# Moving the feed-forward weight preparation (high/low splits, transposes, up-bias) into the last attention super-block, with the SBUF layout rearranged for it

A Trainium2 kernel in raw Bass, reviewed for correctness before it was run.

## The reference

~~~python
import numpy as np
import jax
import jax.numpy as jnp
def _softmax(x, axis=-1):
    return jax.nn.softmax(x, axis=axis)
def _gelu(x):
    return jax.nn.gelu(x, approximate=True)
def _silu(x):
    return jax.nn.silu(x)
def _sigmoid(x):
    return jax.nn.sigmoid(x)
def _layernorm(x, axis=-1, eps=1e-05):
    m = jnp.mean(x, axis=axis, keepdims=True)
    v = jnp.var(x, axis=axis, keepdims=True)
    return (x - m) / jnp.sqrt(v + eps)
def _scatter_add(tgt, idx, src, axis=0):
    return tgt.at[idx].add(src)
def _segment_sum(src, seg, n):
    return jax.ops.segment_sum(src, seg, n)
kernel_name = 'mk_prb_d1_jaxref_r4_5739b7'
def setup_inputs(seed: int=0):
    np.random.seed(seed)
    _w = jnp.asarray
    def _L0_attn_setup():
        import jax, jax.numpy as jnp
        import numpy as np
        NUM_HEADS = 16
        key = jax.random.key(seed)
        k1, k2, k3 = jax.random.split(key, 3)
        B, D, N = (2, 512, 256)
        x = jax.random.normal(k1, (B, D, N), dtype=jnp.float32)
        W_qkv = jax.random.normal(k2, (N, 3 * N), dtype=jnp.float32) * (1.0 / np.sqrt(N))
        b_qkv = jax.random.normal(k3, (3 * N,), dtype=jnp.float32) * 0.01
        return {'x': x, 'W_qkv': W_qkv, 'b_qkv': b_qkv}
    _L0_attn_in = _L0_attn_setup()
    def _L0_ffn_setup():
        import jax, jax.numpy as jnp
        import numpy as np
        D_MODEL = 256
        EXPANSION = 4
        D_HIDDEN = D_MODEL * EXPANSION
        NUM_STAGES = int(np.log2(D_HIDDEN))
        def butterfly(y, weights, dim):
            lead = y.shape[:-1]
            for stage in range(weights.shape[0]):
                s = 2 ** stage
                nb = dim // (2 * s)
                yr = y.reshape(*lead, nb, 2, s)
                a = yr[..., 0, :]
                b = yr[..., 1, :]
                w = weights[stage].reshape(nb, s, 2, 2)
                na = w[..., 0, 0] * a + w[..., 0, 1] * b
                nb2 = w[..., 1, 0] * a + w[..., 1, 1] * b
                y = jnp.stack([na, nb2], axis=-2).reshape(*lead, dim)
            return y
        key = jax.random.key(seed)
        ks = jax.random.split(key, 6)
        B, S = (4, 512)
        x = jax.random.normal(ks[0], (B, S, D_MODEL), jnp.float32)
        W_exp = jax.random.normal(ks[1], (D_MODEL, D_HIDDEN), jnp.float32) * 0.02
        b_exp = jnp.zeros((D_HIDDEN,), jnp.float32)
        up_weights = jax.random.normal(ks[2], (NUM_STAGES, D_HIDDEN // 2, 2, 2), jnp.float32) * 0.02
        up_bias = jnp.zeros((D_HIDDEN,), jnp.float32)
        down_weights = jax.random.normal(ks[3], (NUM_STAGES, D_HIDDEN // 2, 2, 2), jnp.float32) * 0.02
        W_con = jax.random.normal(ks[4], (D_HIDDEN, D_MODEL), jnp.float32) * 0.02
        b_con = jnp.zeros((D_MODEL,), jnp.float32)
        down_bias = jnp.zeros((D_MODEL,), jnp.float32)
        return dict(x=x, W_exp=W_exp, b_exp=b_exp, up_weights=up_weights, up_bias=up_bias, down_weights=down_weights, W_con=W_con, b_con=b_con, down_bias=down_bias)
    _L0_ffn_in = _L0_ffn_setup()
    _d = {'L0_attn_x': _L0_attn_in['x'], 'L0_attn_W_qkv': _L0_attn_in['W_qkv'], 'L0_attn_b_qkv': _L0_attn_in['b_qkv'], 'L0_ffn_W_exp': _L0_ffn_in['W_exp'], 'L0_ffn_b_exp': _L0_ffn_in['b_exp'], 'L0_ffn_up_weights': _L0_ffn_in['up_weights'], 'L0_ffn_up_bias': _L0_ffn_in['up_bias'], 'L0_ffn_down_weights': _L0_ffn_in['down_weights'], 'L0_ffn_W_con': _L0_ffn_in['W_con'], 'L0_ffn_b_con': _L0_ffn_in['b_con'], 'L0_ffn_down_bias': _L0_ffn_in['down_bias']}
    _x0 = _d['L0_attn_x']
    _d['L0_attn_x'] = jax.random.normal(jax.random.fold_in(jax.random.key(seed), 1), (2, 4096, 256), dtype=_x0.dtype)
    del _x0
    return _d
def reference(L0_attn_x, L0_attn_W_qkv, L0_attn_b_qkv, L0_ffn_W_exp, L0_ffn_b_exp, L0_ffn_up_weights, L0_ffn_up_bias, L0_ffn_down_weights, L0_ffn_W_con, L0_ffn_b_con, L0_ffn_down_bias):
    def _L0_attn_ref(x, W_qkv, b_qkv):
        import jax, jax.numpy as jnp
        import numpy as np
        NUM_HEADS = 16
        B, D, N = x.shape
        H = NUM_HEADS
        p = N // H
        qkv = (x @ W_qkv + b_qkv).reshape(B, D, 3, H, p).transpose(2, 0, 3, 1, 4)
        q, k, v = (qkv[0], qkv[1], qkv[2])
        scores = jax.nn.softmax(jnp.einsum('bhip,bhjp->bhij', q, k), axis=-1)
        out = jnp.einsum('bhij,bhjp->bhip', scores, v)
        return out.reshape(B, D, N)
    def _L0_ffn_ref(x, W_exp, b_exp, up_weights, up_bias, down_weights, W_con, b_con, down_bias):
        import jax, jax.numpy as jnp
        import numpy as np
        D_MODEL = 256
        EXPANSION = 4
        D_HIDDEN = D_MODEL * EXPANSION
        NUM_STAGES = int(np.log2(D_HIDDEN))
        def butterfly(y, weights, dim):
            lead = y.shape[:-1]
            for stage in range(weights.shape[0]):
                s = 2 ** stage
                nb = dim // (2 * s)
                yr = y.reshape(*lead, nb, 2, s)
                a = yr[..., 0, :]
                b = yr[..., 1, :]
                w = weights[stage].reshape(nb, s, 2, 2)
                na = w[..., 0, 0] * a + w[..., 0, 1] * b
                nb2 = w[..., 1, 0] * a + w[..., 1, 1] * b
                y = jnp.stack([na, nb2], axis=-2).reshape(*lead, dim)
            return y
        h = jnp.einsum('bsd,dh->bsh', x, W_exp) + b_exp
        h = butterfly(h, up_weights, D_HIDDEN)
        h = jax.nn.gelu(h + up_bias, approximate=False)
        h = butterfly(h, down_weights, D_HIDDEN)
        y = jnp.einsum('bsh,hd->bsd', h, W_con) + b_con
        return y + down_bias
    x = L0_attn_x
    xn = _layernorm(x, axis=-1)
    x = x + _L0_attn_ref(xn, L0_attn_W_qkv, L0_attn_b_qkv) + _L0_ffn_ref(xn, L0_ffn_W_exp, L0_ffn_b_exp, L0_ffn_up_weights, L0_ffn_up_bias, L0_ffn_down_weights, L0_ffn_W_con, L0_ffn_b_con, L0_ffn_down_bias)
    return x
_drawn_inputs = setup_inputs
def setup_inputs(seed=0):
    import zlib
    import numpy as np
    out = dict(_drawn_inputs(seed))
    spreads = {'L0_ffn_b_exp': (0.0, 0.1),
     'L0_ffn_up_bias': (0.0, 0.1),
     'L0_ffn_b_con': (0.0, 0.1),
     'L0_ffn_down_bias': (0.0, 0.1)}
    factors = {'L0_attn_b_qkv': 4.322}
    for name, (base, spread) in spreads.items():
        noise = np.random.default_rng([zlib.crc32(name.encode()), seed]).standard_normal(out[name].shape)
        drawn = base * np.exp(spread * noise) if base else spread * noise
        out[name] = jnp.asarray(drawn.astype(out[name].dtype))
    for name, factor in factors.items():
        out[name] = (out[name] * factor).astype(out[name].dtype)
    return out
~~~

## The kernel before

This version passed the check below.

Parts that the change does not touch are left out, as marked.

~~~python
from contextlib import ExitStack
from itertools import accumulate
import concourse.bass as bass
from concourse import mybir
F32 = mybir.dt.float32
BF16 = mybir.dt.bfloat16
F32R = mybir.dt.float32r
ALU = mybir.AluOpType
ACT = mybir.ActivationFunctionType
AX_X = mybir.AxisListType.X
P = 128
BANK = 512
EPS = 1e-5
HEADS = 16
class Chain:
    def __init__(self, engine, sem, done=0):
        self.engine, self.sem, self.done = engine, sem, done
    def __call__(self, instruction):
        self.done = self.done + 1
        instruction.then_inc(self.sem, 1)
        self.engine.wait_ge(self.sem, self.done)
def attention_and_butterfly_ffn(nc, x, w_qkv, b_qk_columns, b_v, w_exp, b_exp, up_planes, up_bias_columns, down_planes,
                                w_con_t, b_con, down_bias, out):
    B, N, D = x.shape
    HD = D // HEADS
    KD = D // P
    TILES = B * N // P
    CT = BANK // P
    CHUNKS = TILES // CT
    HID = w_exp.shape[1]
    HT = HID // P
    STAGES = up_planes.shape[0]
    PAIRS = HID // 2
    QB = 2048
    SUPER = B * N * HEADS // QB
    QG = QB // BANK
    QT = QB // P
    KT = N // P
    PARTS = 2
    ROWS = 3 * HD
    VW = 32
    MAX_PARTS = 2
    HALF_N = N // 2
    HALF_P = P // 2
    UNITS = KT // 2
    EXPS = QG * KT
    PIECES = N // BANK
    TILES_ALL = SUPER * QT
    UNITS_ALL = SUPER * UNITS
    TURN_TILE = 2
    AHEAD = QT + 5
    COLUMNS = PIECES - 1
    PAIRS_OF_TILE = PIECES // 2
    PAIRED = QT + TURN_TILE
    WEIGHT_OPS = 36
    LOWEST = -3.4e38
    q_dram = nc.dram_tensor("q_parts", [PARTS, B * D, N], F32, kind="Internal").ap()
    k_dram = nc.dram_tensor("k_parts", [PARTS, B * D, N], F32, kind="Internal").ap()
    diff_dram = nc.dram_tensor("k_difference_parts", [PARTS, B * D, BANK], F32, kind="Internal").ap()
    v_dram = nc.dram_tensor("v_columns", [B * HEADS, P, KT, HD], F32, kind="Internal").ap()
    xnt_dram = nc.dram_tensor("xn_transposed", [P, KD, B * N], F32, kind="Internal").ap()
    x_tiles = x.rearrange("b (t p) d -> p (b t) d", p=P)
    out_tiles = out.rearrange("b (t p) d -> p (b t) d", p=P)
    with ExitStack() as ctx:
        before_ffn = ctx.enter_context(ExitStack())
        def sb(name, shape, dt=F32, until=ctx):
            return until.enter_context(nc.sbuf_tensor(name, shape, dt))
        def sem(name):
            return ctx.enter_context(nc.semaphore(name))
        psum = ctx.enter_context(nc.psum_tensor("psum", [P, 8, BANK], F32))
        y = sb("y", [P, TILES, D])
        ident = sb("ident", [P, P])
        ident_bf = sb("ident_bf", [P, P], BF16)
        one = sb("one", [1, 2])
        warm = sb("warm", [1, 2])
        w_up = sb("w_up", [P, 3, HID])
        w_down_t = sb("w_down_t", [P, KD, HID])
        planes = sb("planes", [P, 2, 4, PAIRS], until=before_ffn)
        fold = sb("fold", [P, 3, PAIRS], until=before_ffn)
        q_rows = [sb("q_rows0", [P, QB], F32R, until=before_ffn)]
        k_rows = [sb("k_rows0", [P, HALF_N], F32R, until=before_ffn)]
        k_diff = [sb("k_diff0", [P, BANK], F32R, until=before_ffn)]
        prepare = ctx.enter_context(ExitStack())
        def row(vector, n=P):
            return vector.rearrange("(a d) -> a d", a=1).to_broadcast([n, vector.shape[0]])
        wqkv = sb("wqkv", [P, KD, 3 * D], until=prepare)
        bqk = sb("bqk", [P, 2 * KD], until=prepare)
        bv = sb("bv", [P, D], until=prepare)
        btail = sb("btail", [P, 2, D], until=prepare)
        stats = sb("stats", [P, 2 * CT, 6], until=prepare)
# ... lines 91 to 103 left out
        LOADS, K_LOADS = 4, 6
# ... lines 105 to 111 left out
        def load_k(sp, head, slot):
            rows = bass.ds(HD * head, HD)
            for half in range(2):
                for first, count in ((0, 2), (2, 1)):
                    src = k_dram[0:count, rows, HALF_N * half:HALF_N * half + HALF_N]
                    lower = HALF_P * half + HD * first
                    sp.dma_start(k_rows[slot][lower:lower + HD * count, :].bitcast(F32), src).then_inc(s_k[slot], 16)
            for first, count in ((0, 2), (2, 1)):
                lower = HALF_P + HD * first
# ... lines 121 to 153 left out
        IN_ROW = CHUNKS // B
        DIFF_FROM, DIFF_TO = IN_ROW - 2, IN_ROW - 1
        with nc.Block() as block:
            @block.gpsimd
            def _(pool):
                nc.gpsimd.memset(ident[:, :], 0.0).then_inc(s_ident, 1)
                nc.gpsimd.memset(ident_bf[:, :], 0.0).then_inc(s_ident, 1)
                nc.gpsimd.memset(one[:, :], 1.0).then_inc(s_ident, 1)
                nc.gpsimd.memset(eps[:, :], EPS).then_inc(s_ident, 1)
                pool.wait_ge(s_ident, 4)
# ... lines 164 to 167 left out
                pool.wait_ge(s_w, 16 * 5)
                nc.gpsimd.tensor_tensor(btail[:, 0, :], btail[:, 0, :], btail[:, 1, :], ALU.add).then_inc(s_res, 1)
                pool.wait_ge(s_res, 1)
                tail_bias = btail[:, 0, :].unsqueeze(1).to_broadcast([P, CT, D])
# ... lines 172 to 257 left out
            def _(dve):
# ... lines 259 to 270 left out
                def normalise(c, p, again=True):
# ... lines 272 to 276 left out
                    for t in range(CT):
                        nc.vector.tensor_scalar(xn[:, CT * p + t, :], x_tile(c, t), mv[:, CT * p + t, 0:1],
                                                rstd[:, p, t:t + 1], ALU.subtract, ALU.mult).then_inc(s_xn, 1)
                for c in range(2):
                    moments(c, 0, c, again=False)
# ... lines 282 to 284 left out
                def low_part(c, m):
                    dve.wait_ge(s_high, 2 * KD * c + m + 1)
                    high = in_chunk_order(m, parts[:, PARTS * m, :].bitcast(F32))
                    nc.vector.scalar_tensor_tensor(in_chunk_order(m, parts[:, PARTS * m + 1, :]), from_chunk(m),
                                                   bqk[:, m:m + 1], high, ALU.add, ALU.subtract).then_inc(s_parts, 1)
                def step(c, i, p, before, left):
                    if left > 2:
# ... lines 292 to 297 left out
                    for m in range(KD, 2 * KD):
# ... lines 299 to 302 left out
                        if of_row == DIFF_TO:
                            dve.wait_ge(s_high, 2 * KD * c + m + 1)
                            dve.wait_ge(s_kept, KD * b + k + 1)
                            nc.vector.tensor_tensor(k_kept[:, k, :], k_kept[:, k, :], ps_qk[:, m, :], ALU.subtract).then_inc(s_diff, 1)
                        low_part(c, m)
                    if of_row == DIFF_TO:
                        for k in range(KD):
                            dve.wait_ge(s_diff_high, KD * b + k + 1)
                            nc.vector.tensor_tensor(diff_parts[:, PARTS * k + 1, :], k_kept[:, k, :],
                                                    diff_parts[:, PARTS * k, :].bitcast(F32), ALU.subtract).then_inc(s_diff_low, 1)
                    if before > 1:
                        dve.wait_ge(s_v_out[p], 16 * i)
# ... lines 315 to 322 left out
            def _(pe):
                def transposes(c, p, first=False):
# ... lines 325 to 327 left out
                    for k in range(KD):
                        for t in range(CT):
                            last = nc.tensor.transpose(ps_xt[:, k, P * t:P * t + P],
                                                       xn[:, CT * p + t, P * k:P * k + P], ident[:, :])
                    last.then_inc(s_xt_ps, 1)
                pe.wait_ge(s_ident, 6)
                transposes(0, 0, first=True)
                pe.wait_ge(s_w, 16 * 5)
                def step(c, i, p, before, left):
# ... lines 337 to 339 left out
                    for m in range(2 * KD):
                        if m == KD and left > 1:
                            transposes(c + 1, 1 - p)
                        for k in range(KD):
                            last = nc.tensor.matmul(ps_qk[:, m, :], wqkv[:, k, P * m:P * m + P],
                                                    xnt[:, KD * p + k, :], start=(k == 0), stop=(k == KD - 1))
                        last.then_inc(s_qk_ps, 1)
                    if before:
                        pe.wait_ge(s_v, 2 * c)
                    for t in range(CT):
                        for k in range(KD):
                            last = nc.tensor.matmul(ps_v[:, t // 2, (t % 2) * D:(t % 2) * D + D],
                                                    xnt[:, KD * p + k, P * t:P * t + P],
                                                    wqkv[:, k, 2 * D:3 * D], start=(k == 0), stop=(k == KD - 1))
                        if t % 2:
                            last.then_inc(s_v_ps, 1)
                chunk_loop(step)
        prepare.close()
        probs = sb("probs", [P, 4, QG * BANK], until=before_ffn)
        v_cols = sb("v_cols", [P, 2 * KT, VW], until=before_ffn)
        q_rows += [sb(f"q_rows{n}", [P, QB], F32R, until=before_ffn) for n in range(1, 4)]
        k_rows += [sb("k_rows1", [P, HALF_N], F32R, until=before_ffn)]
        k_diff += [sb("k_diff1", [P, BANK], F32R, until=before_ffn)]
        o_t = sb("o_t", [P, QT, VW], until=before_ffn)
        maxima = sb("maxima", [P, 2, QT * COLUMNS], until=before_ffn)
        neg_max = sb("neg_max", [P, QT], until=before_ffn)
        neg_parts = sb("neg_parts", [P, MAX_PARTS * QT], BF16, until=before_ffn)
        neg_rows = sb("neg_rows", [MAX_PARTS * QT, P], F32R, until=before_ffn)
        recip = sb("recip", [P, QT], until=before_ffn)
        spill = sb("spill", [P, 2, BANK], until=before_ffn)
# ... lines 370 to 373 left out
        PIECE = [(1, 0), (1, 1), (0, 0), (1, 2), (0, 1), (0, 2), (1, 3), (0, 3)]
        DIFFERENCE, MERGED = 3, 6
        SCORE = [(r // 2 % 2, 2 * (r // 4) + r % 2) for r in range(2 * QG)]
        LAST_OF_HALF = [max(r for r in range(2 * QG) if SCORE[r][0] == h) for h in range(2)]
# ... lines 378 to 386 left out
        PAIR = [(1, 0), (0, 0), (1, 1), (0, 1)]
# ... lines 388 to 419 left out
        s_exp = sem("exps_done")
        s_pv = sem("probs_used")
        s_o_free = sem("sums_transposed")
        s_recip = sem("sums_inverted")
        s_evac = sem("sums_added")
        s_plane = [sem(f"planes_loaded{n}") for n in range(2)]
        s_wld = sem("ffn_weights_loaded")
        s_fold = sem("pool_chain")
        FIN = 3
        def wait_for_stores(engine):
            for m in range(2 * KD):
                engine.wait_ge(s_parts_out[m], 16 * CHUNKS)
            for p in range(2):
                engine.wait_ge(s_v_out[p], 16 * CHUNKS // 2)
                engine.wait_ge(s_xt_out[p], 16 * CHUNKS // 2)
        with nc.Block() as block:
            @block.gpsimd
            def _(pool):
                wait_for_stores(pool)
# ... lines 439 to 443 left out
                chain(nc.gpsimd.memset(w_up[:, 2, :], 0.0))
                pool.dma_start(w_up[:, 0:KD, :], w_exp.rearrange("(k p) n -> p k n", p=P)).then_inc(s_wld, 16)
                pool.dma_start(w_up[0:1, 2, :], row(b_exp, 1)).then_inc(s_wld, 16)
                pool.dma_start(w_down_t[:, :, :], w_con_t.rearrange("(k p) n -> p k n", p=P)).then_inc(s_wld, 16)
                turns = [(w_up, 3, up_planes, s) for s in range(STAGES)]
                turns += [(w_down_t, KD, down_planes, s) for s in reversed(range(STAGES))]
                rows_of_turns = [(n, r) for n, turn in enumerate(turns) for r in range(turn[1])]
                mult, add = ALU.mult, ALU.add
                def load_planes(n):
                    _, _, src, s = turns[n]
                    flat = src[s].rearrange("a b k -> (a b k)")
                    pool.dma_start(planes[:, n % 2, :, :].rearrange("p a k -> p (a k)"), row(flat)).then_inc(s_plane[n % 2], 16)
                def fold_weights(k):
                    n, r = rows_of_turns[k // 6]
# ... lines 458 to 486 left out
                def scale_and_add(s):
# ... lines 488 to 490 left out
                    dst = y[:, s:s + 1, :].rearrange("p o (t d) -> p (o t) d", d=HD)
                    nc.gpsimd.tensor_tensor(dst, dst, dims, ALU.add).then_inc(s_evac, 1)
                load_planes(0)
                for s in range(SUPER):
                    for k in range(WEIGHT_OPS * s, min(WEIGHT_OPS * s + WEIGHT_OPS, 6 * len(rows_of_turns))):
                        fold_weights(k)
                    scale_and_add(s)
                pool.wait_ge(s_evac, SUPER)
            @block.sync
            def _(sp):
# ... lines 501 to 503 left out
                def place_neg(m):
                    sp.wait_ge(s_region_free, vector_uses[use_of["neg", m]])
                    for lower in (0, HALF_P):
                        dst = q_rows[m % 4][lower + ROWS:lower + ROWS + MAX_PARTS, :].bitcast(F32)
# ... lines 508 to 522 left out
                    if more:
                        load_q(sp, head, s % 2, (s + 2) % 4)
                    if more and s % 2 == 0:
                        load_k(sp, head, head % 2)
                        if s > 0:
                            sp.wait_ge(s_pv, KT * s)
                        load_v(head, head % 2)
                    if s + 1 < SUPER:
                        place_neg(s + 1)
                sp.wait_ge(s_neg_in, 2 * 16 * SUPER)
                sp.wait_ge(s_ones_in, 16 * 4)
                for n in range(4):
                    sp.wait_ge(s_q[n], 16 * LOADS * SUPER // 4)
                for n in range(2):
                    sp.wait_ge(s_k[n], 16 * K_LOADS * SUPER // 4)
                    sp.wait_ge(s_vc[n], 16 * SUPER // 4)
            @block.scalar
            def _(act):
                def exp(u, r):
                    half, g = SCORE[r]
                    if g == 0 and u >= 2:
                        act.wait_ge(s_pv, 2 * (u - 2) + half + 1)
                    act.wait_ge(s_score, 2 * QG * u + r + 1)
                    nc.scalar.activation(probs[:, 2 * (u % 2) + half, BANK * g:BANK * g + BANK],
                                         ps_s[:, r % 4, :], ACT.Exp).then_inc(s_exp, 1)
# ... lines 548 to 554 left out
                def rectify_pair(n, i):
                    nth = PAIRS_OF_TILE * n + i
                    act.wait_ge(s_diff_ps, nth + 1)
                    if nth >= QG:
                        act.wait_ge(s_region_free, vector_uses[use_of[(nth - QG) // PAIRS_OF_TILE, "second",
                                                                      (nth - QG) % PAIRS_OF_TILE]])
                    nc.scalar.activation(probs[:, 3, BANK * (nth % QG):BANK * (nth % QG) + BANK],
                                         region(use_of[n, "apart", i]), ACT.Relu).then_inc(s_spilled, 1)
                def rectify(n):
                    act.wait_ge(s_diff_ps, spilled(n))
                    if n >= PAIRED + 2:
                        act.wait_ge(s_region_free, vector_uses[use_of[n - 2, MERGED]])
                    nc.scalar.activation(spill[:, n % 2, :], region(use_of[n, DIFFERENCE]), ACT.Relu).then_inc(s_spilled, 1)
                minus_k()
                for n in range(PAIRED):
# ... lines 570 to 589 left out
            def _(dve):
                def reduce_piece(n, j):
# ... lines 592 to 594 left out
                    if j == MERGED:
                        dve.wait_ge(s_spilled, spilled(n))
                        dve.wait_ge(s_region, vector_uses[use])
                        nc.vector.tensor_tensor_reduce(merged[:, :], region(use), spill[:, n % 2, :], 1.0, LOWEST,
                                                       ALU.add, ALU.max, accum_out=largest).then_inc(s_region_free, 1)
                    else:
                        dve.wait_ge(s_region, vector_uses[use])
                        nc.vector.tensor_reduce(largest, region(use), axis=AX_X, op=ALU.max).then_inc(s_region_free, 1)
                def reduce_pair(n, i):
                    use, nth = use_of[n, "second", i], PAIRS_OF_TILE * n + i
                    column = COLUMNS * (n % QT) + i
                    dve.wait_ge(s_spilled, nth + 1)
                    dve.wait_ge(s_region, vector_uses[use])
                    largest_of_pair = probs[:, 2, BANK * (nth % QG):BANK * (nth % QG) + BANK // 2].bitcast(BF16)
                    nc.vector.tensor_tensor_reduce(largest_of_pair, region(use), probs[:, 3, BANK * (nth % QG):BANK * (nth % QG) + BANK],
                                                   1.0, LOWEST, ALU.add, ALU.max,
                                                   accum_out=maxima[:, n // QT % 2, column:column + 1]).then_inc(s_region_free, 1)
                def negate(m):
                    dve.wait_ge(s_region_free, vector_uses[use_of[(QT - 1, "second", PAIRS_OF_TILE - 1) if m == 0 else
                                                                  (QT * m + QT - 1, PIECES - 1)]])
                    nc.vector.tensor_reduce(neg_max[:, :], maxima[:, m % 2, :].rearrange("p (t r) -> p t r", t=QT),
                                            axis=AX_X, op=ALU.max, negate=True).then_inc(s_fin, 1)
                def high_part(m):
                    dve.wait_ge(s_fin, FIN * m + 1)
                    nc.vector.tensor_copy(neg_parts[:, 0:QT], neg_max[:, :]).then_inc(s_fin, 1)
                def low_part(m):
                    dve.wait_ge(s_fin, FIN * m + 2)
                    nc.vector.tensor_tensor(neg_parts[:, QT:2 * QT], neg_max[:, :], neg_parts[:, 0:QT],
                                            ALU.subtract).then_inc(s_fin, 1)
                def copy_rows(m):
                    use = use_of["neg", m]
                    if m > 0:
                        dve.wait_ge(s_neg_in, 2 * 16 * m)
                    dve.wait_ge(s_region, vector_uses[use])
                    turned = region(use)[0:MAX_PARTS * QT, 0:P // 2].bitcast(BF16)
                    nc.vector.tensor_copy(neg_rows[:, :], turned).then_inc(s_region_free, 1)
                def turn(s):
                    dve.wait_ge(s_pv, KT * s + KT)
                    if s > 0:
                        dve.wait_ge(s_evac, s)
                    nc.vector.transpose(o_t[:, :, :].rearrange("p t v -> p (t v)"), ps_o).then_inc(s_o_free, 1)
                def invert(s):
                    dve.wait_ge(s_o_free, s + 1)
                    nc.vector.reciprocal(recip[:, :], o_t[:, :, HD]).then_inc(s_recip, 1)
                nc.vector.memset(maxima[:, :, :], LOWEST).then_inc(s_lowest, 1)
                dve.wait_ge(s_lowest, 1)
                for n in range(TILES_ALL + AHEAD + 1):
                    m, t = divmod(n, QT)
                    s, u = divmod(n - AHEAD, QT)
                    if m > 0 and t == TURN_TILE and m <= SUPER:
                        copy_rows(m - 1)
                    for j in range(PIECES):
                        if n < PAIRED:
                            if j % 2 == 0:
# ... lines 649 to 651 left out
                        if 0 < m <= SUPER and t == 1:
                            if j == 1:
                                negate(m - 1)
                            if j == 2:
                                high_part(m - 1)
                            if j == 4:
                                low_part(m - 1)
                        if s > 0 and u == 0 and j == 1:
                            invert(s - 1)
                    if s >= 0 and u == QT - 1:
                        turn(s)
            @block.tensor
            def _(pe):
                def free_region(use):
                    before = use_before[use]
                    if before is not None and by_vector[before]:
                        pe.wait_ge(s_region_free, vector_uses[before])
                    if before is not None and by_scalar[before]:
                        pe.wait_ge(s_spilled, scalar_uses[before])
                def pairs(n, i):
# ... lines 672 to 674 left out
                    for what, keys, second in (("apart", k_rows[0], 0), ("apart", k_rows[1], 1), ("second", k_rows[0], 1)):
                        for pair in (i, i + 1):
# ... lines 677 to 683 left out
                            if what == "second":
                                last.then_inc(s_region, 1)
                            elif keys is k_rows[1]:
                                last.then_inc(s_diff_ps, 1)
                def piece(n, j):
                    if j == DIFFERENCE:
# ... lines 690 to 703 left out
                def neg_to_rows(m):
# ... lines 705 to 707 left out
                    turned = region(use)[0:MAX_PARTS * QT, 0:P // 2].bitcast(BF16)
                    nc.tensor.transpose(turned, neg_parts[:, :], ident_bf[:, :]).then_inc(s_region, 1)
                def score(u, r):
                    if u >= UNITS_ALL:
# ... lines 712 to 719 left out
                    nc.tensor.matmul(ps_s[:, r % 4, :], k_rows[s // 2 % 2][lower:lower + ROWS + MAX_PARTS, key:key + P],
                                     q_rows[s % 4][lower:lower + ROWS + MAX_PARTS, BANK * g:BANK * g + BANK],
                                     start=True, stop=True).then_inc(s_score, 1)
                def sums(u, half):
                    s, at = divmod(u, UNITS)
                    head = s // 2
                    if at == 0 and half == 0:
                        if s > 0:
                            pe.wait_ge(s_o_free, s)
                        pe.wait_ge(s_vc[head % 2], 16 * (head // 2 + 1))
                    pe.wait_ge(s_exp, 2 * QG * u + LAST_OF_HALF[half] + 1)
                    for g in range(QG):
                        last = nc.tensor.matmul(ps_o[VW * g:VW * g + VW, :], v_cols[:, KT * (head % 2) + UNITS * half + at, :],
                                                probs[:, 2 * (u % 2) + half, BANK * g:BANK * g + BANK],
                                                start=(at == 0 and half == 0), stop=(at == UNITS - 1 and half == 1))
                    last.then_inc(s_pv, 1)
                pe.wait_ge(s_k[0], 16 * K_LOADS)
                pe.wait_ge(s_minus, 2)
                for n in range(PAIRED):
                    for i in range(0, PAIRS_OF_TILE, 2):
                        pairs(n, i)
                piece(PAIRED - 1, DIFFERENCE)
                for n in range(PAIRED, AHEAD):
                    if n == QT + TURN_TILE:
                        neg_to_rows(0)
                    for j in range(PIECES):
                        piece(n, j)
                    if n == AHEAD - 2:
                        pe.wait_ge(s_ones_in, 16 * 4)
                        pe.wait_ge(s_region_free, PAIRS_OF_TILE * PAIRED)
                        pe.wait_ge(s_spilled, PAIRS_OF_TILE * PAIRED)
                        for r in range(QG):
# ... lines 752 to 768 left out
                    piece(n, 4)
                    score(u + 1, 4)
                    score(u + 1, 5)
                    piece(n, 5)
                    score(u + 1, 6)
                    score(u + 1, 7)
                    piece(n, 6)
                    piece(n, 7)
                    sums(u, 1)
        before_ffn.close()
        xnt2 = sb("xnt2", [P, 2 * KD, BANK])
        xn_high = sb("xn_high", [P, 2 * KD, BANK], F32R)
        xn_low = sb("xn_low", [P, 2 * KD, BANK], F32R)
        gelus = sb("gelus", [P, 2, BANK])
        hidden_high = sb("hidden_high", [P, HT, BANK], F32R)
        hidden_low = sb("hidden_low", [P, HT, BANK], F32R)
        w_up_high = sb("w_up_high", [P, KD, HID], F32R)
        w_up_low = sb("w_up_low", [P, KD, HID], F32R)
        w_down_high = sb("w_down_high", [P, HT, D], F32R)
        w_down_low = sb("w_down_low", [P, HT, D], F32R)
        bias_up = sb("bias_up", [P, 2, HT])
        ps_h = psum[:, 0:4, :]
        ps_d = psum[:, 4:8, :]
        s_bup = sem("up_bias_loaded")
        s_wt_ps = sem("w_down_transposed")
        s_wt_high = sem("w_down_high_parts")
        s_wt = sem("w_down_split")
        s_wu_high = sem("w_up_high_parts")
        s_wu = sem("w_up_split")
        s_xp_high = sem("xn_high_parts")
        s_xp = sem("xn_split")
        s_bias_ps = sem("bias_row_turned")
        s_bias = sem("bias_added")
        s_xnt2 = [sem(f"xn_transposed_loaded{n}") for n in range(2)]
        s_h_ps = sem("hidden_multiplied")
        s_h = sem("gelu_done")
        s_h_high = sem("hidden_high_parts")
        s_h_low = sem("hidden_split")
        s_d_ps = sem("down_multiplied")
        s_d = sem("down_added")
        s_out = sem("out_stored")
        def ffn_loop(engine, step):
            for p in range(2):
                step(p, 0, p, p == 0)
            with engine.Fori(1, CHUNKS // 2) as i:
                for p in range(2):
                    step(2 * i + p, i, p, False)
        with nc.Block() as block:
            @block.sync
            def _(sp):
                sp.dma_start(bias_up[:, 0, :], up_bias_columns).then_inc(s_bup, 16)
                def load(c, p):
                    sp.dma_start(xnt2[:, KD * p:KD * p + KD, :], xnt_dram[:, :, bass.ds(BANK * c, BANK)]).then_inc(s_xnt2[p], 16)
                load(0, 0)
                load(1, 1)
                def step(c, p, more=True):
                    if more:
                        sp.wait_ge(s_xp, c + 1)
                        load(c + 2, p)
                    sp.wait_ge(s_d, c + 1)
# ... lines 829 to 831 left out
                    for p in range(2):
                        step(2 * i + p, p)
                for p in range(2):
                    step(CHUNKS - 2 + p, p, more=False)
                sp.wait_ge(s_out, 16 * CHUNKS)
                for p in range(2):
                    sp.wait_ge(s_xnt2[p], 16 * CHUNKS // 2)
            @block.tensor
            def _(pe):
                for m in range(HT):
                    if m == 4:
                        for n in range(HT):
                            last = nc.tensor.matmul(ps_d[:, 0, n:n + 1], w_up[0:1, 2, P * n:P * n + P], one[0:1, 0:1],
                                                    start=True, stop=True)
                        last.then_inc(s_bias_ps, 1)
                    if m >= 4:
                        pe.wait_ge(s_wt, m - 3)
                    for k in range(KD):
                        last = nc.tensor.transpose(ps_h[:, m % 4, P * k:P * k + P],
                                                   w_down_t[:, k, P * m:P * m + P], ident[:, :])
                    last.then_inc(s_wt_ps, 1)
                pe.wait_ge(s_wt, HT)
                pe.wait_ge(s_wu, KD)
                pe.wait_ge(s_bias, 1)
                def up(c, i, p, first):
                    pe.wait_ge(s_xp, c + 1)
                    for m in range(HT):
                        if m >= 4:
                            pe.wait_ge(s_h, HT * c + m - 3)
                        elif not first:
                            pe.wait_ge(s_h, HT * c)
                        passes = [(w, x, k) for k in range(KD)
                                  for w, x in ((w_up_high, xn_high), (w_up_low, xn_high), (w_up_high, xn_low))]
                        for n, (w, x, k) in enumerate(passes):
                            last = nc.tensor.matmul(ps_h[:, m % 4, :], w[:, k, P * m:P * m + P], x[:, KD * p + k, :],
                                                    start=(n == 0), stop=(n == len(passes) - 1))
                        last.then_inc(s_h_ps, 1)
                def down(c, p, first):
                    if not first:
                        pe.wait_ge(s_d, c)
                    for m in range(HT):
                        pe.wait_ge(s_h_low, HT * c + m + 1)
                        for t in range(CT):
                            for n, (h, w) in enumerate(((hidden_high, w_down_high), (hidden_low, w_down_high),
                                                        (hidden_high, w_down_low))):
                                last = nc.tensor.matmul(ps_d[:, t, 0:D], h[:, m, P * t:P * t + P], w[:, m, :],
                                                        start=(m == 0 and n == 0), stop=(m == HT - 1 and n == 2))
                    last.then_inc(s_d_ps, 1)
                def step(c, i, p, first):
                    up(c, i, p, first)
                    down(c, p, first)
                ffn_loop(pe, step)
            @block.scalar
            def _(act):
                for k in range(KD):
                    nc.scalar.copy(w_up_high[:, k, :], w_up[:, k, :]).then_inc(s_wu_high, 1)
                nc.scalar.activation(warm[0:1, 1:2], one[0:1, 0:1], ACT.Gelu)
                act.wait_ge(s_bias, 1)
                def step(c, i, p, first):
                    for m in range(HT):
                        act.wait_ge(s_h_ps, HT * c + m + 1)
                        if not first or m >= 2:
                            act.wait_ge(s_h_low, HT * c + m - 1)
                        nc.scalar.activation(gelus[:, m % 2, :], ps_h[:, m % 4, :], ACT.Gelu,
                                             bias=bias_up[:, 1, m:m + 1]).then_inc(s_h, 1)
                        act.wait_ge(s_h, HT * c + m + 1)
                        nc.scalar.copy(hidden_high[:, m, :], gelus[:, m % 2, :]).then_inc(s_h_high, 1)
                ffn_loop(act, step)
            @block.vector
            def _(dve):
                def split_xn(c, i, p):
                    slot = slice(KD * p, KD * p + KD)
                    dve.wait_ge(s_xnt2[p], 16 * (i + 1))
                    nc.vector.tensor_copy(xn_high[:, slot, :], xnt2[:, slot, :]).then_inc(s_xp_high, 1)
                    dve.wait_ge(s_xp_high, c + 1)
                    nc.vector.tensor_tensor(xn_low[:, slot, :], xnt2[:, slot, :], xn_high[:, slot, :].bitcast(F32),
                                            ALU.subtract).then_inc(s_xp, 1)
                def w_down_high_part(m):
                    dve.wait_ge(s_wt_ps, m + 1)
                    nc.vector.tensor_copy(w_down_high[:, m, :], ps_h[:, m % 4, 0:D]).then_inc(s_wt_high, 1)
                w_down_high_part(0)
                for m in range(HT):
                    if m % 4 < 3:
                        w_down_high_part(m + 1)
                    dve.wait_ge(s_wt_high, m + 1)
                    nc.vector.tensor_tensor(w_down_low[:, m, :], ps_h[:, m % 4, 0:D], w_down_high[:, m, :].bitcast(F32),
                                            ALU.subtract).then_inc(s_wt, 1)
                    if m == 3:
                        w_down_high_part(4)
                for k in range(KD):
                    dve.wait_ge(s_wu_high, k + 1)
                    nc.vector.tensor_tensor(w_up_low[:, k, :], w_up[:, k, :], w_up_high[:, k, :].bitcast(F32),
                                            ALU.subtract).then_inc(s_wu, 1)
                split_xn(0, 0, 0)
                dve.wait_ge(s_bup, 16)
                dve.wait_ge(s_bias_ps, 1)
                nc.vector.tensor_tensor(bias_up[:, 1, :], bias_up[:, 0, :], ps_d[:, 0, 0:HT], ALU.add).then_inc(s_bias, 1)
                def step(c, i, p, left):
                    for m in range(HT):
                        dve.wait_ge(s_h_high, HT * c + m + 1)
                        nc.vector.tensor_tensor(hidden_low[:, m, :], gelus[:, m % 2, :], hidden_high[:, m, :].bitcast(F32),
                                                ALU.subtract).then_inc(s_h_low, 1)
                    if left > 1:
                        split_xn(c + 1, i + p, 1 - p)
                    dve.wait_ge(s_d_ps, c + 1)
                    tiles = y[:, bass.ds(CT * c, CT), :]
                    nc.vector.tensor_tensor(tiles, ps_d[:, :, 0:D], tiles, ALU.add).then_inc(s_d, 1)
                with dve.Fori(0, CHUNKS // 2 - 1) as i:
                    for p in range(2):
# ... lines 941 to 943 left out
def kernel(L0_attn_x, L0_attn_W_qkv, L0_attn_b_qkv, L0_ffn_W_exp, L0_ffn_b_exp, L0_ffn_up_weights, L0_ffn_up_bias,
# ... lines 945 to 947 left out
    from concourse.bass_utils import run_bass_kernel_spmd
    def planes(weights):
        return np.ascontiguousarray(np.asarray(weights).transpose(0, 2, 3, 1))
    def columns(vector):
        return np.asarray(vector).reshape(-1, P).T
    D = L0_attn_x.shape[-1]
# ... lines 954 to 964 left out
    for name, a in data.items():
        a = np.ascontiguousarray(a)
        arrays[f"in_{name}"] = a
        args.append(nc.dram_tensor(f"in_{name}", a.shape, mybir.dt.from_np(a.dtype), kind="ExternalInput").ap())
    shape = data["x"].shape
    out = nc.dram_tensor("out", shape, F32, kind="ExternalOutput").ap()
# ... lines 971 to 974 left out
~~~

## The change

The feed-forward block used to open with a serial prologue: transposing the folded down weights, splitting both weight matrices into float32r high and low parts, and building the up bias. This version does that work on TensorE and VectorE during the last of the 64 attention super-blocks, where the maxima pieces are finished and three PSUM banks are idle. The split weights go into `q_rows` 0 to 2 and `k_rows` 0, which no longer serve attention by then and now live to the end. `planes` and `fold` move into the space freed by `prepare`, so the feed-forward block can begin its matmuls almost at once.

~~~diff
--- before.py
+++ after.py
@@ -74,12 +74,11 @@
         one = sb("one", [1, 2])
         warm = sb("warm", [1, 2])
         w_up = sb("w_up", [P, 3, HID])
         w_down_t = sb("w_down_t", [P, KD, HID])
-        planes = sb("planes", [P, 2, 4, PAIRS], until=before_ffn)
-        fold = sb("fold", [P, 3, PAIRS], until=before_ffn)
-        q_rows = [sb("q_rows0", [P, QB], F32R, until=before_ffn)]
-        k_rows = [sb("k_rows0", [P, HALF_N], F32R, until=before_ffn)]
+        q_rows = [sb(f"q_rows{n}", [P, QB], F32R) for n in range(3)]
+        k_rows = [sb("k_rows0", [P, HALF_N], F32R)]
+        bias_up = sb("bias_up", [P, 2, HT])
         k_diff = [sb("k_diff0", [P, BANK], F32R, until=before_ffn)]
         prepare = ctx.enter_context(ExitStack())
         def row(vector, n=P):
             return vector.rearrange("(a d) -> a d", a=1).to_broadcast([n, vector.shape[0]])
@@ -355,10 +354,12 @@
                             last.then_inc(s_v_ps, 1)
                 chunk_loop(step)
         prepare.close()
         probs = sb("probs", [P, 4, QG * BANK], until=before_ffn)
+        planes = sb("planes", [P, 2, 4, PAIRS], until=before_ffn)
+        fold = sb("fold", [P, 3, PAIRS], until=before_ffn)
         v_cols = sb("v_cols", [P, 2 * KT, VW], until=before_ffn)
-        q_rows += [sb(f"q_rows{n}", [P, QB], F32R, until=before_ffn) for n in range(1, 4)]
+        q_rows += [sb("q_rows3", [P, QB], F32R, until=before_ffn)]
         k_rows += [sb("k_rows1", [P, HALF_N], F32R, until=before_ffn)]
         k_diff += [sb("k_diff1", [P, BANK], F32R, until=before_ffn)]
         o_t = sb("o_t", [P, QT, VW], until=before_ffn)
         maxima = sb("maxima", [P, 2, QT * COLUMNS], until=before_ffn)
@@ -425,8 +426,21 @@
         s_plane = [sem(f"planes_loaded{n}") for n in range(2)]
         s_wld = sem("ffn_weights_loaded")
         s_fold = sem("pool_chain")
         FIN = 3
+        s_bup = sem("up_bias_loaded")
+        s_wt_ps = sem("w_down_transposed")
+        s_wt_high = sem("w_down_high_parts")
+        s_wt = sem("w_down_split")
+        s_wu_high = sem("w_up_high_parts")
+        s_wu = sem("w_up_split")
+        s_bias_ps = sem("bias_row_turned")
+        s_bias = sem("bias_added")
+        w_up_high, w_up_low = (q_rows[n][:, :].rearrange("p (k n) -> p k n", k=KD) for n in (0, 1))
+        w_down_high, w_down_low = (rows[:, :].rearrange("p (m d) -> p m d", m=HT) for rows in (q_rows[2], k_rows[0]))
+        LAST = UNITS_ALL - UNITS
+        def turned_weights(m):
+            return psum[:, 4 + m % 3, 0:D]
         def wait_for_stores(engine):
             for m in range(2 * KD):
                 engine.wait_ge(s_parts_out[m], 16 * CHUNKS)
             for p in range(2):
@@ -528,8 +542,9 @@
                             sp.wait_ge(s_pv, KT * s)
                         load_v(head, head % 2)
                     if s + 1 < SUPER:
                         place_neg(s + 1)
+                sp.dma_start(bias_up[:, 0, :], up_bias_columns).then_inc(s_bup, 16)
                 sp.wait_ge(s_neg_in, 2 * 16 * SUPER)
                 sp.wait_ge(s_ones_in, 16 * 4)
                 for n in range(4):
                     sp.wait_ge(s_q[n], 16 * LOADS * SUPER // 4)
@@ -635,8 +650,26 @@
                     nc.vector.transpose(o_t[:, :, :].rearrange("p t v -> p (t v)"), ps_o).then_inc(s_o_free, 1)
                 def invert(s):
                     dve.wait_ge(s_o_free, s + 1)
                     nc.vector.reciprocal(recip[:, :], o_t[:, :, HD]).then_inc(s_recip, 1)
+                def split_w_up(k):
+                    if k == 0:
+                        dve.wait_ge(s_evac, SUPER - 2)
+                        dve.wait_ge(s_score, 2 * QG * LAST)
+                    nc.vector.tensor_copy(w_up_high[:, k, :], w_up[:, k, :]).then_inc(s_wu_high, 1)
+                    dve.wait_ge(s_wu_high, k + 1)
+                    nc.vector.tensor_tensor(w_up_low[:, k, :], w_up[:, k, :], w_up_high[:, k, :].bitcast(F32),
+                                            ALU.subtract).then_inc(s_wu, 1)
+                def split_w_down(m):
+                    dve.wait_ge(s_wt_ps, m + 1)
+                    nc.vector.tensor_copy(w_down_high[:, m, :], turned_weights(m)).then_inc(s_wt_high, 1)
+                    dve.wait_ge(s_wt_high, m + 1)
+                    nc.vector.tensor_tensor(w_down_low[:, m, :], turned_weights(m), w_down_high[:, m, :].bitcast(F32),
+                                            ALU.subtract).then_inc(s_wt, 1)
+                def add_bias():
+                    dve.wait_ge(s_bup, 16)
+                    dve.wait_ge(s_bias_ps, 1)
+                    nc.vector.tensor_tensor(bias_up[:, 1, :], bias_up[:, 0, :], psum[:, 4, 0:HT], ALU.add).then_inc(s_bias, 1)
                 nc.vector.memset(maxima[:, :, :], LOWEST).then_inc(s_lowest, 1)
                 dve.wait_ge(s_lowest, 1)
                 for n in range(TILES_ALL + AHEAD + 1):
                     m, t = divmod(n, QT)
@@ -657,8 +690,14 @@
                             if j == 4:
                                 low_part(m - 1)
                         if s > 0 and u == 0 and j == 1:
                             invert(s - 1)
+                    if s == SUPER - 1 and u < KD:
+                        split_w_up(u)
+                    if s == SUPER - 1 and u < HT:
+                        split_w_down(u)
+                    if s == SUPER - 1 and u == HT + 1:
+                        add_bias()
                     if s >= 0 and u == QT - 1:
                         turn(s)
             @block.tensor
             def _(pe):
@@ -737,8 +776,23 @@
                 pe.wait_ge(s_minus, 2)
                 for n in range(PAIRED):
                     for i in range(0, PAIRS_OF_TILE, 2):
                         pairs(n, i)
+                def turn_weights(m):
+                    if m == 0:
+                        pe.wait_ge(s_evac, SUPER - 2)
+                        pe.wait_ge(s_region_free, vector_uses[use_of["neg", SUPER - 1]])
+                    if m >= 3:
+                        pe.wait_ge(s_wt, m - 2)
+                    for k in range(KD):
+                        last = nc.tensor.transpose(turned_weights(m)[:, P * k:P * k + P], w_down_t[:, k, P * m:P * m + P], ident[:, :])
+                    last.then_inc(s_wt_ps, 1)
+                def turn_bias():
+                    pe.wait_ge(s_wt, HT)
+                    for n in range(HT):
+                        last = nc.tensor.matmul(psum[:, 4, n:n + 1], w_up[0:1, 2, P * n:P * n + P], one[0:1, 0:1],
+                                                start=True, stop=True)
+                    last.then_inc(s_bias_ps, 1)
                 piece(PAIRED - 1, DIFFERENCE)
                 for n in range(PAIRED, AHEAD):
                     if n == QT + TURN_TILE:
                         neg_to_rows(0)
@@ -774,32 +828,23 @@
                     score(u + 1, 7)
                     piece(n, 6)
                     piece(n, 7)
                     sums(u, 1)
+                    if LAST <= u < LAST + HT:
+                        turn_weights(u - LAST)
+                    if u == LAST + HT + 1:
+                        turn_bias()
         before_ffn.close()
         xnt2 = sb("xnt2", [P, 2 * KD, BANK])
         xn_high = sb("xn_high", [P, 2 * KD, BANK], F32R)
         xn_low = sb("xn_low", [P, 2 * KD, BANK], F32R)
         gelus = sb("gelus", [P, 2, BANK])
         hidden_high = sb("hidden_high", [P, HT, BANK], F32R)
         hidden_low = sb("hidden_low", [P, HT, BANK], F32R)
-        w_up_high = sb("w_up_high", [P, KD, HID], F32R)
-        w_up_low = sb("w_up_low", [P, KD, HID], F32R)
-        w_down_high = sb("w_down_high", [P, HT, D], F32R)
-        w_down_low = sb("w_down_low", [P, HT, D], F32R)
-        bias_up = sb("bias_up", [P, 2, HT])
         ps_h = psum[:, 0:4, :]
         ps_d = psum[:, 4:8, :]
-        s_bup = sem("up_bias_loaded")
-        s_wt_ps = sem("w_down_transposed")
-        s_wt_high = sem("w_down_high_parts")
-        s_wt = sem("w_down_split")
-        s_wu_high = sem("w_up_high_parts")
-        s_wu = sem("w_up_split")
         s_xp_high = sem("xn_high_parts")
         s_xp = sem("xn_split")
-        s_bias_ps = sem("bias_row_turned")
-        s_bias = sem("bias_added")
         s_xnt2 = [sem(f"xn_transposed_loaded{n}") for n in range(2)]
         s_h_ps = sem("hidden_multiplied")
         s_h = sem("gelu_done")
         s_h_high = sem("hidden_high_parts")
@@ -815,9 +860,8 @@
                     step(2 * i + p, i, p, False)
         with nc.Block() as block:
             @block.sync
             def _(sp):
-                sp.dma_start(bias_up[:, 0, :], up_bias_columns).then_inc(s_bup, 16)
                 def load(c, p):
                     sp.dma_start(xnt2[:, KD * p:KD * p + KD, :], xnt_dram[:, :, bass.ds(BANK * c, BANK)]).then_inc(s_xnt2[p], 16)
                 load(0, 0)
                 load(1, 1)
@@ -837,23 +881,10 @@
                 for p in range(2):
                     sp.wait_ge(s_xnt2[p], 16 * CHUNKS // 2)
             @block.tensor
             def _(pe):
-                for m in range(HT):
-                    if m == 4:
-                        for n in range(HT):
-                            last = nc.tensor.matmul(ps_d[:, 0, n:n + 1], w_up[0:1, 2, P * n:P * n + P], one[0:1, 0:1],
-                                                    start=True, stop=True)
-                        last.then_inc(s_bias_ps, 1)
-                    if m >= 4:
-                        pe.wait_ge(s_wt, m - 3)
-                    for k in range(KD):
-                        last = nc.tensor.transpose(ps_h[:, m % 4, P * k:P * k + P],
-                                                   w_down_t[:, k, P * m:P * m + P], ident[:, :])
-                    last.then_inc(s_wt_ps, 1)
                 pe.wait_ge(s_wt, HT)
                 pe.wait_ge(s_wu, KD)
-                pe.wait_ge(s_bias, 1)
                 def up(c, i, p, first):
                     pe.wait_ge(s_xp, c + 1)
                     for m in range(HT):
                         if m >= 4:
@@ -882,10 +913,8 @@
                     down(c, p, first)
                 ffn_loop(pe, step)
             @block.scalar
             def _(act):
-                for k in range(KD):
-                    nc.scalar.copy(w_up_high[:, k, :], w_up[:, k, :]).then_inc(s_wu_high, 1)
                 nc.scalar.activation(warm[0:1, 1:2], one[0:1, 0:1], ACT.Gelu)
                 act.wait_ge(s_bias, 1)
                 def step(c, i, p, first):
                     for m in range(HT):
@@ -905,28 +934,9 @@
                     nc.vector.tensor_copy(xn_high[:, slot, :], xnt2[:, slot, :]).then_inc(s_xp_high, 1)
                     dve.wait_ge(s_xp_high, c + 1)
                     nc.vector.tensor_tensor(xn_low[:, slot, :], xnt2[:, slot, :], xn_high[:, slot, :].bitcast(F32),
                                             ALU.subtract).then_inc(s_xp, 1)
-                def w_down_high_part(m):
-                    dve.wait_ge(s_wt_ps, m + 1)
-                    nc.vector.tensor_copy(w_down_high[:, m, :], ps_h[:, m % 4, 0:D]).then_inc(s_wt_high, 1)
-                w_down_high_part(0)
-                for m in range(HT):
-                    if m % 4 < 3:
-                        w_down_high_part(m + 1)
-                    dve.wait_ge(s_wt_high, m + 1)
-                    nc.vector.tensor_tensor(w_down_low[:, m, :], ps_h[:, m % 4, 0:D], w_down_high[:, m, :].bitcast(F32),
-                                            ALU.subtract).then_inc(s_wt, 1)
-                    if m == 3:
-                        w_down_high_part(4)
-                for k in range(KD):
-                    dve.wait_ge(s_wu_high, k + 1)
-                    nc.vector.tensor_tensor(w_up_low[:, k, :], w_up[:, k, :], w_up_high[:, k, :].bitcast(F32),
-                                            ALU.subtract).then_inc(s_wu, 1)
                 split_xn(0, 0, 0)
-                dve.wait_ge(s_bup, 16)
-                dve.wait_ge(s_bias_ps, 1)
-                nc.vector.tensor_tensor(bias_up[:, 1, :], bias_up[:, 0, :], ps_d[:, 0, 0:HT], ALU.add).then_inc(s_bias, 1)
                 def step(c, i, p, left):
                     for m in range(HT):
                         dve.wait_ge(s_h_high, HT * c + m + 1)
                         nc.vector.tensor_tensor(hidden_low[:, m, :], gelus[:, m % 2, :], hidden_high[:, m, :].bitcast(F32),
~~~

## The check

The check is the build for the chip, then a run in the instruction-level simulator with its race detector on. The run must end, and the outputs must be finite and agree with the reference within bounds. The ways it can end:

A. it passes
B. a data race: two accesses to the same memory (SBUF, PSUM or DRAM) that nothing orders, a PSUM bank conflict among them
C. a semaphore race: a wait that different increments can meet, or an increment or clear that is not ordered with a wait and can change what the wait sees
D. deadlock or hang: instructions wait on each other for ever, whether the build finds the cycle, the simulator stops, or the run times out
E. NaN or inf turns up in an output or on the way
F. wrong values: finite, but they differ from the reference by more than the check allows
G. a read of memory that was never written or still holds another tile's data, or an access out of bounds
H. the build refuses the kernel: no space, an operand or instruction that the hardware rules do not allow, or a check of the builder such as low-precision accumulation
I. the chip stops the program with an error

## The review, before the run

Sizes: SUPER=64, UNITS=16, UNITS_ALL=1024, LAST=1008, QT=16, AHEAD=21, HT=8, KD=2.

**Reuse of `q_rows[0..2]` and `k_rows[0]`.** Scores read `q_rows[s % 4]` and `k_rows[s // 2 % 2]`. The last super-block, s=63, uses `q_rows[3]` and `k_rows[1]`. Slots 0, 1 and 2 were last used at s=60, 61 and 62, and `k_rows[0]` at s=61. `dve.wait_ge(s_score, 2 * QG * LAST)` is 8064, which is every score of units 0 to 1007. Pieces for tiles up to 1023 end at u=1002. The q, k and neg DMAs into these slots must land before the scores that use them, so the score wait covers them too. Safe.

**Folded weights final.** 50 rows times 6 operations is 300, and at 36 per super-block they end at s=8. GpSimd chains them before later `s_evac` increments. Both engines wait for `s_evac` at 62. Safe.

**PSUM.** `turned_weights(m)` uses banks 4 to 6. Scores take four banks and `ps_o` one, leaving three for regions. The definitions are not shown; this relies on regions being 4 to 6 and `ps_o` being 7. The last region use is neg 63, transposed at n=1026 (u=1005). `pe.wait_ge(s_region_free, vector_uses[use_of["neg", SUPER - 1]])` waits for its copy-out, and transitively for ScalarE's earlier region reads. Bank reuse at m>=3 waits `s_wt >= m-2`, the second read of tile m-3. `turn_bias` waits `s_wt >= 8` before rewriting bank 4. Safe under that layout.

**Bank 4 in the last block.** TensorE no longer waits on `s_bias`. Its first `ps_d` write needs `s_h_low`, which follows `s_h_high` from ScalarE, which first waited `s_bias`. Ordered.

**Deadlock.** VectorE reaches s=63, u=0 at n=1029, after `turn(62)` and `invert(62)`. It then waits `s_wt_ps >= 1`, given at the end of TensorE's u=1008. That step needs `s_o_free >= 63`, the exps and `s_evac >= 62`, all available by then. Later TensorE waits need only earlier VectorE splits and the exps. `add_bias` (u=9) needs `s_bias_ps` from u=1017 and `s_bup` from sync after its loop. No attention matmul depends on `add_bias`. No cycle.

**Counts.** `s_wt_ps`, `s_wt_high` and `s_wt` reach 8. `s_wu_high` and `s_wu` reach 2. `s_bias`, `s_bias_ps` and one `s_bup` DMA each occur once. Each semaphore has one producer.

**Last block's buffers.** `xnt2` now lies over `k_diff0` and `probs`, where before it lay over `planes`. The sync DMA has no wait of its own against the last sums, so the block boundary must order it. The earlier version already needed that boundary: VectorE adds to `y` without waiting for `s_evac` 64, which GpSimd's closing wait covers. VectorE's `turn(63)` waits for the last sums before the boundary. Safe.

**SBUF space.** Allocation remains last-in, first-out. The attention peak grows only by `bias_up`, 64 bytes per partition. Listed tensors total about 211,300 bytes before hidden ones, against roughly 212,992 usable according to the Trainium skill's SBUF page. Tight but probably enough. The first block shrinks, and the last needs about 181 KB.

**Shapes and numerics.** 2048 columns view as 2×1024 or 8×256. VectorE `tensor_copy` to F32R replaces a ScalarE copy, as already done for `xn_high`. `add_bias` has a single PSUM input. No new unwritten reads.

**Least trusted place.** `planes`, `fold` and the shifted `v_cols` now cover different bytes of the old `prepare` tensors. GpSimd's `wait_for_stores` names parts, v and xn stores, but not the k-difference store. If only sync waits for that store in the second block, a GpSimd write or planes load could race with it. A wait before the first block ends is more likely.

A 74%, B 12%, C 1%, D 3%, E 1%, F 3%, G 1%, H 5%, I 0%.

Forecast: A.

## The result

The version passed the check. It also gave the right result on a Trainium2 chip.

## Which parts matter

Each of these was run through the same check:

- the change without its part at lines 639 to 661 (from `nc.vector.memset(maxima[:, :, :], LOWEST).then_inc(s_lowest, 1)`) of the kernel before: deadlocked ("DeadlockException: Deadlock detected! / simulate(): machine quiescent with 44 timeline(s) still parked — deadlock: /   core 0 I-24758: parked on SemWait { wait: SyncWait { sync_type: semaphore, id: 148, ant_name: Some("scores_multiplied"), wait_mode: sem_ge_imm, wait_value: Some(8105), wait_reg: None }, receive_overhead_ns: 8 }")
- the change without its part at lines 841 to 928 (from `for m in range(HT):`) of the kernel before: failed with a data race ("PsumBankConflict: PSUM bank conflict (core 0): DVE READ(psum) and the earlier PE WRITE(psum) both use PSUM bank 0, partitions 0-31, and nothing orders them: the earlier instruction is PE instruction #25122 and engine DVE is only synchronized with PE instructions through #25120. Two engines may not access one 2048-byte PSUM bank within the same 32-partition quadrant at the same time, reads included and whether or not their bytes overlap (here partitions 0-127 on PE and 0-127 on DVE): the bank is one single-ported RAM per partition and the hardware does no")

## Why

**The two halves of the moved work keep pace.** TensorE's `turn_weights(m)` and VectorE's `split_w_down(m)` both sit in the last super-block. TensorE calls its half at the end of trip u = 1008 + m. From m = 3 on it first waits `pe.wait_ge(s_wt, m - 2)`, because only three banks rotate through `psum[:, 4 + m % 3, 0:D]`. VectorE's calls stand after `invert(62)` in its own stream. `split_w_up(0)` waits for `s_evac` at 62 and `s_score` at 8064, and each `split_w_down(m)` waits on TensorE for the transposes up to the same m.

The run without VectorE's functions and their calls shows what depends on this. In TensorE's order, `turn_weights(3)` closes trip u = 1011. The visible scores of unit 1013 belong to trip 1012, so they come after it. TensorE waits there for `s_wt` to reach 1, which nobody raises. ScalarE's first exponential of unit 1013 waits `2 * QG * u + r + 1` = 8 × 1013 + 1 = 8105. That is exactly the value in the report, on "scores_multiplied".

**The old prologue had to go.** Semaphores keep their counts into the feed-forward block, so `s_wt_ps` is already 8 when that block opens. With lines 841 to 928 left in, TensorE transposes into bank 0 again. VectorE's `dve.wait_ge(s_wt_ps, m + 1)` passes at once on the old counts. The report is a PSUM bank conflict between a VectorE read and a TensorE write in bank 0, with nothing ordering them. The restored `w_down_high_part` and the restored transposes fit it. In the shipped version each of these semaphores has one producer, and TensorE only confirms `s_wt` at HT and `s_wu` at KD.

**Borrowed SBUF.** The weights go into `q_rows[0..2]` and `k_rows[0]`. Super-block 63 uses `q_rows[3]` and `k_rows[1]`. VectorE waits `dve.wait_ge(s_score, 2 * QG * LAST)`, which is 8064: every score of units 0 to 1007, hence super-blocks 0 to 62. `turn(62)`, earlier in VectorE's own stream, has already waited for `s_pv` at KT * 62 + KT = 2016, and TensorE raises that count after those scores, so the score wait states an order that already holds (no run removed it). These tensors now live in `ctx`. Left in `before_ffn`, they would be given back while the last block still reads weights from them (not run).

**Borrowed PSUM.** `turn_weights(0)` waits for the copy-out of the last "neg" use, after which the region banks should be idle. `turn_bias` waits `s_wt` at 8 before it writes bank 4 again. Later `down` writes bank 4 only after `s_h_low`, which follows `s_h_high` from ScalarE. ScalarE first waits `act.wait_ge(s_bias, 1)`, so dropping `pe.wait_ge(s_bias, 1)` is covered.

**Final weights.** There are 50 rows of 6 operations, 300 in all. At 36 per super-block they end at s = 8, far before `s_evac` reaches 62. Waiting for 64 instead should deadlock VectorE: `invert(63)` stands later in its own order and should be what the last addition needs (not run; the body of `scale_and_add` is partly left out).

**Not settled.** The map of regions, scores and `ps_o` to banks is left out, as are the waits that order stores in the first block. The pass supports both as a whole. No run removed the `s_score`, `s_evac` or "neg" waits singly. No timing is shown.

## On a chip

The version also gave the right result on a Trainium2 chip, so the simulator's verdict held there; the result states this, and no speed is shown. On the page "PSUM — Partial Sum Buffer", the Trainium skill says that near the edge of an overlap colliding reads can return wrong data even without the error, so safety in banks 4 to 6 rests on the waits in the code more than on one clean run.

## The review in hindsight

The forecast was right. The deciding step was following both engines through the last super-block: "Later TensorE waits need only earlier VectorE splits", together with bank reuse "at m>=3 waits `s_wt >= m-2`". The first run with a part left out stops at the score count this predicts when the splits are missing.

The line "Each semaphore has one producer" also carried weight. The second run restores a second set of increments of `s_wt_ps` and ends in a bank conflict that fits waits met by the old counts. The review did not spell out why the removal was necessary, but its count was correct.

The 8064 score wait and the slot parity were worked out with numbers, and the indirect order from `s_bias` to bank 4 was traced wait by wait. The review did not note that `turn(62)` already implies the score wait. The order across the block boundary was inferred from the earlier passing version, which already needed it for `y`.

The remaining doubt went to the k-difference store and to hidden SBUF tensors. Both depend on lines that are left out, and the pass closes them: the kernel built, and no race was reported.

## What to carry to other kernels

When work moves from one block into an earlier one and keeps its semaphores, check that the old producers and the waits that paced them go together: counts persist, and a leftover wait for a count already reached is met at once by the earlier increments. Check also that each later reader of the moved results still has an order behind them, as `s_wt` at HT, `s_wu` at KD and ScalarE's wait on `s_bias` give here. When two engines hand work through a few rotating banks, find the first trip at which the producer waits for the consumer, and check what else stands behind that wait in the producer's stream. Here a missing consumer stopped the attention scores as well as the weight preparation.
